# Two cross-attention layers with a ternary and a ReLU feed-forward

A Trainium2 kernel in raw Bass, and a series of changes to it. Each change is traced through the code, then its result is given.

The kernel takes 2048 rows in eight units of 256 and runs attention layer 0, a ternary feed-forward, attention layer 1 and an expert feed-forward, with layer norms between them. Each engine has its own instruction stream, written as one Python function, and units move through software-pipelined slots indexed by `s`. The tensor engine does projections, scores and transposes, the scalar engine exponentials and high fp16 halves, the vector engine low halves and statistics, and the pool engine constants, normalisation and the low halves of the probabilities. Order comes from explicit semaphores, among them one per kind of result in each `Stage`, `c_pool` and `c_dve` for links within an engine, and `s_const`, which counts the constants in the order in which the pool builds them. Buffers such as `xn`, `lns`, `p32` and `ph` rotate through two or four slots, which count waits protect.

## The inputs

The reference program's inputs, by name, type and shape:

~~~text
x: float32 [2, 1024, 256]
ctx_1024: float32 [2, 77, 256]
fside_BxSxS2_0: float32 [2, 1024, 77]
g_xattn: float32 [2]
g_ffn: float32 [2]
L0_xattn_w_q: float32 [256, 256]
L0_xattn_w_k: float32 [256, 256]
L0_xattn_w_v: float32 [256, 256]
L0_xattn_w_o: float32 [256, 256]
L0_ffn_w1: float32 [1024, 256]
L0_ffn_w2: float32 [256, 1024]
L1_xattn_Wq: float32 [256, 256]
L1_xattn_bq: float32 [256]
L1_xattn_Wk: float32 [256, 256]
L1_xattn_bk: float32 [256]
L1_xattn_Wv: float32 [256, 256]
L1_xattn_bv: float32 [256]
L1_xattn_Wo: float32 [256, 256]
L1_xattn_bo: float32 [256]
L1_xattn_distance_scaling: float32 []
L1_ffn_router_w: float32 [8, 256]
L1_ffn_router_b: float32 [8]
L1_ffn_w1: float32 [8, 256, 1024]
L1_ffn_b1: float32 [8, 1024]
L1_ffn_w2: float32 [8, 1024, 256]
L1_ffn_b2: float32 [8, 256]
L1_ffn_gamma: float32 [256]
L1_ffn_beta: float32 [256]
~~~

## The kernel

This version passes the check below. Parts that the changes do not touch are left out, as marked.

~~~python
import numpy as np
from contextlib import ExitStack
import concourse.bass as bass
from concourse import mybir
F32, F16 = mybir.dt.float32, mybir.dt.float16
ALU = mybir.AluOpType
ACT = mybir.ActivationFunctionType
AX = mybir.AxisListType
B, S, D, H, KEYS, HID = 2, 1024, 256, 16, 77, 1024
HD = D // H
N = B * S
NT = N // 128
UR = 256
NU = N // UR
UPB = NU // B
DK = D // 128
FK = HID // 128
HH = H // 2
TPH = 5
KR = -(-HH * KEYS // TPH)
KC = KR * TPH
VW = HD + 1
VH0 = [t * KR // KEYS for t in range(TPH)]
VHN = [min(HH, ((t + 1) * KR - 1) // KEYS + 1) - VH0[t] for t in range(TPH)]
SLOTS = max(VHN)
M0 = 128 - 2 * H
SX = 16.0
SW = 16.0
SY = SX * SW
SK = 16.0
SSC = SY * SK / HD ** -0.5
SM = 1024.0
SV = 64.0
SONE = SV / SX
SHIFT = 8.0
MAGIC = 1.5 * 2.0 ** 23
EPS = 1e-5
def build(nc, io):
    es = ExitStack()
    with es:
        def sb(name, shape, dt=F32):
            return es.enter_context(nc.sbuf_tensor(name, shape, dt))
        def sem(name):
            return es.enter_context(nc.semaphore(name))
        id32 = sb("id32", [128, 128])
        id16 = sb("id16", [128, 128], F16)
        idm = sb("idm", [128, 128], F16)
        ones32 = sb("ones32", [128, 128])
        hmask = sb("hmask", [128, HH], F16)
        selm = sb("selm", [128, 2, KC], F16)
        sel, mind = selm[0:KEYS, 0, :], selm[M0:, :, :]
        vm = sb("vm", [KR, TPH, SLOTS])
        xs = sb("xs", [128, NT, D])
# ... lines 54 to 77 left out
        NSC = 5
# ... lines 79 to 107 left out
        oT = [sb(f"oT_{p}", [128, 2, DK, UR], F16) for p in ("hi", "lo")]
        xn = sb("xn", [128, 2, 2, D]); xnk = tw_raw[:, :, :].rearrange("p a (t d) -> p (a t) d", d=D)
        xq = sb("xq", [128, 2, 2, D], F16)
        st = sb("st", [128, 4, 2, 6]); mv = sb("mv", [128, 4, 2, 2]); lns = sb("lns", [128, 4, 6, 2])
# ... lines 112 to 119 left out
        def psum(name, banks):
            return es.enter_context(nc.psum_tensor(name, [128, banks, 512], F32))
# ... lines 122 to 125 left out
        def hps(n):
            return (psD2, psR)[n % 2][:, :, :].rearrange("p b c -> p (b c)")
        def hTps(j):
            return psBE[:, j, :][:, :].bitcast(F16)[:, 0:FK * 128].rearrange("p (c r) -> p c r", c=FK)
        def eps_(n):
            return (psD2[:, 0, :], psD2[:, 1, :], psQ, psT[1])[n % 4]
# ... lines 132 to 136 left out
        d_out = [sem(f"d_out{i}") for i in (0, 1)]
        s_const = sem("s_const")
        s_gate = sem("s_gate"); s_gsc = sem("s_gsc")
        s_abs = sem("s_abs"); s_wsp = sem("s_wsp"); s_ws = sem("s_ws"); s_tw = sem("s_tw"); s_tr = sem("s_tr")
# ... lines 141 to 149 left out
            def __init__(self, tag, names):
                self.s = {n: sem(f"{n}_{tag}") for n in names.split()}
            def __getitem__(self, n):
                return self.s[n]
        A = [Stage(f"a{l}", "pq pm pmT psc ppv poT pwo pxT qhi qlo mx ms mTc exp phi plo norm oTh oTl res app xn q1 xTh xTl")
             for l in (0, 1)]
        F = Stage("f0", "pm1 phT pm2 pxT gelu amax q1 hq hTc res xn xb xTh xTl")
        E = Stage("f1", "pm1 pm2 relu hlo y xgb xb out")
        L0 = Stage("l0", "xn pxT xTh xTl")
        C_ONES, C_ID, C_HMASK, C_SEL, C_VM, C_MIND, C_ID16, C_IDM = range(1, 9)
        def ge(eng, s, n):
            if n > 0:
                eng.wait_ge(s, n)
        def parts(tile, u):
            return [t[:, :, u * UR:(u + 1) * UR] for t in tile]
# ... lines 165 to 185 left out
            for u in range(NU):
                sp.wait_ge(E["out"], u + 1)
                sp.dma_start(io["out"][u * UR:(u + 1) * UR, :].rearrange("(t p) d -> p t d", p=128),
                             y32[:, u % 2, :, :]).then_inc(d_out[u % 2], 16)
            for i in (0, 1):
                sp.wait_ge(d_out[i], 16 * NU // 2)
        @block.gpsimd
        def _(pool):
            def link(i):
                n_pool[0] += 1
                i.then_inc(c_pool, 1)
                pool.wait_ge(c_pool, n_pool[0])
            def diag(t, v):
                link(nc.gpsimd.memset(t[:, :], 0.0))
                nc.gpsimd.affine_select(out=t[:, :], in_=t[:, :], compare_op=ALU.not_equal, fill=v, base=0,
                                        pattern=[[-1, 128]], channel_multiplier=1).then_inc(s_const, 1)
            def keys_low(l):
                pool.wait_ge(s_ks, l + 1)
                for c in range(DK):
                    for b in range(B):
                        i = nc.gpsimd.tensor_tensor(
                            kt[1][:, c, b, 0:HH * KEYS].rearrange("p (h k) -> p h k", h=HH),
                            ksp[1][:, c:c + 1, b * KEYS:(b + 1) * KEYS].to_broadcast([128, HH, KEYS]),
                            hmask[:, :].unsqueeze(2).to_broadcast([128, HH, KEYS]), ALU.mult)
                i.then_inc(s_ktl, 1)
            def rsqrt(n):
                pool.wait_ge(s_var, n + 1)
                nc.gpsimd.tensor_tensor(lns[:, n % 4, 1, :], lns[:, n % 4, 0, :], mhalf[:, :], ALU.pow).then_inc(s_rs, 1)
            def normalise(n, out, u, scale):
                rsqrt(n)
                g = lns[:, n % 4, :, :]
                pool.wait_ge(s_rs, n + 1)
                link(nc.gpsimd.tensor_tensor(g[:, 2, :], g[:, 1, :], g[:, 1, :], ALU.mult))
                link(nc.gpsimd.tensor_tensor(g[:, 3, :], g[:, 0, :], g[:, 2, :], ALU.mult))
                link(nc.gpsimd.tensor_scalar(g[:, 4, :], g[:, 3, :], -0.5 * scale, 1.5 * scale, ALU.mult, ALU.add))
                link(nc.gpsimd.tensor_tensor(g[:, 5, :], g[:, 4, :], g[:, 1, :], ALU.mult))
                link(nc.gpsimd.tensor_tensor(out, xs[:, 2 * u:2 * u + 2, :],
                                             mv[:, n % 4, :, 0:1].to_broadcast([128, 2, D]), ALU.subtract))
                return nc.gpsimd.tensor_tensor(out, out, g[:, 5, :].unsqueeze(2).to_broadcast([128, 2, D]), ALU.mult)
            nc.gpsimd.memset(epsc[:, 1:2], 1e-9)
            nc.gpsimd.memset(epsc[:, 3:4], MAGIC)
            link(nc.gpsimd.memset(mhalf[:, :], -0.5))
            nc.gpsimd.memset(ones32[:, :], 1.0).then_inc(s_const, 1)
            diag(id32, 1.0)
            link(nc.gpsimd.memset(hmask[:, :], 1.0))
            link(nc.gpsimd.affine_select(out=hmask[:, :], in_=hmask[:, :], compare_op=ALU.is_ge, fill=0.0, base=0,
                                         pattern=[[-HD, HH]], channel_multiplier=1))
            nc.gpsimd.affine_select(out=hmask[:, :], in_=hmask[:, :], compare_op=ALU.is_ge, fill=0.0, base=HD - 1,
                                    pattern=[[HD, HH]], channel_multiplier=-1).then_inc(s_const, 1)
            rsqrt(0)
            link(nc.gpsimd.memset(selm[:, :, :], 0.0))
            selv = sel[:, 0:HH * KEYS].rearrange("p (h k) -> p h k", h=HH)
            link(nc.gpsimd.affine_select(out=selv, in_=selv, compare_op=ALU.not_equal, fill=SM, base=0,
                                         pattern=[[0, HH], [-1, KEYS]], channel_multiplier=1))
            rsqrt(1)
            for p in (0, 1):
                nc.gpsimd.memset(kt[p][:, :, :, HH * KEYS:KC], 0.0)
            nc.gpsimd.memset(vsp[0][:, :, D:D + HD], 0.0)
            nc.gpsimd.memset(vsp[1][:, :, D:D + HD], 0.0).then_inc(s_const, 1)
            link(nc.gpsimd.memset(vm[:, :, :], 1.0 / SM))
            for t in range(TPH):
                v = vm[:, t, :]
                at = KR * t - KEYS * VH0[t]
                link(nc.gpsimd.affine_select(out=v, in_=v, compare_op=ALU.is_ge, fill=0.0, base=at,
                                             pattern=[[-KEYS, SLOTS]], channel_multiplier=1))
                i = nc.gpsimd.affine_select(out=v, in_=v, compare_op=ALU.is_ge, fill=0.0, base=KEYS - 1 - at,
                                            pattern=[[KEYS, SLOTS]], channel_multiplier=-1)
                if t < TPH - 1:
                    link(i)
            i.then_inc(s_const, 1)
            for u in (2, 3):
                pool.wait_ge(L0["pxT"], u - 1)
                normalise(u, xn[:, u % 2, :, :], u, SX).then_inc(L0["xn"], 1)
            keys_low(0)
            selv = selm[0:KEYS, 1, 0:HH * KEYS].rearrange("p (h k) -> p h k", h=HH)
            link(nc.gpsimd.affine_select(out=selv, in_=selv, compare_op=ALU.not_equal, fill=SM, base=0,
                                         pattern=[[0, HH], [-1, KEYS]], channel_multiplier=1))
            for hf in (0, 1):
                v = selm[:, hf, 0:HH * KEYS].rearrange("p (h k) -> p h k", h=HH)
                for part in (0, 1):
                    i = nc.gpsimd.affine_select(out=v, in_=v, compare_op=ALU.not_equal, fill=-SM,
                                                base=-(M0 + HH * hf + H * part), pattern=[[-1, HH], [0, KEYS]],
                                                channel_multiplier=1)
                    if (hf, part) != (1, 1):
                        link(i)
            i.then_inc(s_const, 1)
            diag(id16, 1.0)
            diag(idm, SM)
            def plo_unit(l, u):
                a = A[l]
                for r in range(5):
                    n = 5 * u + r
                    pool.wait_ge(a["phi"], n + 1)
                    ge(pool, a["ppv"], 2 * (u - 1))
                    nc.gpsimd.tensor_tensor(pl[:, u % 2, 2 * r:2 * r + 2, :], p32[:, n % 4, :, :],
                                            ph[:, u % 2, 2 * r:2 * r + 2, :], ALU.subtract).then_inc(a["plo"], 1)
            for s in range(NU + 3):
                if 1 <= s < 3:
                    for u in (2 * s + 2, 2 * s + 3):
                        pool.wait_ge(L0["pxT"], u - 1)
                        normalise(u, xn[:, u % 2, :, :], u, SX).then_inc(L0["xn"], 1)
                if 0 <= s - 1 < NU:
                    plo_unit(0, s - 1)
                u = s - 3
                if 0 <= u < NU:
                    if u == 0:
                        pool.wait_ge(L0["pxT"], NU)
                    ge(pool, A[0]["xn"], 2 * u - 2)
                    normalise(NU + u, xn[:, u % 2, :, :], u, 1.0).then_inc(A[0]["app"], 1)
            pool.wait_ge(s_gsc, 3)
            for u in range(NU):
                if u == 0:
                    pool.wait_ge(A[0]["xn"], 2 * NU)
                if u == 3:
                    pool.wait_ge(A[0]["psc"], 5 * NU)
                    keys_low(1)
                ge(pool, F["pxT"], u - 1)
                normalise(2 * NU + u, xn[:, u % 2, :, :], u, SX).then_inc(F["xn"], 1)
                nc.gpsimd.tensor_tensor(xs[:, 2 * u:2 * u + 2, :], xs[:, 2 * u:2 * u + 2, :],
                                        orow[:, 0:1, :].to_broadcast([128, 2, D]), ALU.add).then_inc(F["xb"], 1)
            pool.wait_ge(s_tw, 8)
            for s in range(NU + 3):
                if 0 <= s - 1 < NU:
                    plo_unit(1, s - 1)
                u = s - 3
                if 0 <= u < NU:
                    normalise(3 * NU + u, xnk[:, 2 * u:2 * u + 2, :], u, SX).then_inc(A[1]["xn"], 1)
            for u in range(NU):
                pool.wait_ge(A[1]["res"], u + 1)
                ge(pool, E["out"], u - 1)
                for j in (0, 1):
                    i = nc.gpsimd.tensor_tensor(xgb[:, u % 2, j, :], xs[:, 2 * u + j, :], gb[:, :], ALU.add)
                i.then_inc(E["xgb"], 1)
                pool.wait_ge(A[1]["pxT"], u + 1)
                nc.gpsimd.tensor_tensor(xnk[:, 2 * u:2 * u + 2, :], xnk[:, 2 * u:2 * u + 2, :],
                                        orow[:, 1:2, :].to_broadcast([128, 2, D]), ALU.add).then_inc(E["xb"], 1)
                rsqrt(4 * NU + u)
        @block.scalar
        def _(act):
            a_ = nc.scalar.activation
            for o, name in ((bc[:, 0:2], "g_xattn"), (bc[:, 2:4], "g_ffn"), (bc[:, 4:5], "dscale"),
                            (bc[:, NSC:NSC + D], "gamma"), (bc[:, NSC + D:], "beta"), (orow[:, 0, :], "bo"), (orow[:, 1, :], "b2")):
                act.dma_start(o, io[name].to_broadcast([128, o.shape[1]])).then_inc(d_row, 16)
            act.dma_start(bq_c[:, :], io["bq"]).then_inc(d_col, 16)
            act.dma_start(bk_c[:, :], io["bk"]).then_inc(d_col, 16)
            act.dma_start(b1_c[:, :], io["b1"]).then_inc(d_col, 16)
            act.dma_start(bv_r[:, :], io["bv"]).then_inc(d_col, 16)
            def tables_kv(l):
                act.wait_ge(s_kp, l + 1)
                ge(act, s_ks, l)
                for c in range(DK):
                    src = psQ[:, c * 256:c * 256 + B * KEYS]
                    if l == 0:
                        i = a_(k32[:, c, :], src, ACT.Copy, scale=SK)
                    else:
                        i = a_(k32[:, c, :], src, ACT.Identity, scale=SK, bias=bks[:, c:c + 1])
                i.then_inc(s_k32, 1)
                act.wait_ge(s_vp, l + 1)
                ge(act, s_v, l)
                a_(v32[:, :, :], psT[1][0:KEYS, :].rearrange("p (b d) -> p b d", b=B), ACT.Copy, scale=SV).then_inc(s_v32, 1)
            def xT_hi(stage, u, bank=psT[1]):
                act.wait_ge(stage["pxT"], u + 1)
                a_(xT[0][:, :, u * UR:(u + 1) * UR], bank[:, :].rearrange("p (c r) -> p c r", c=DK),
                   ACT.Copy).then_inc(stage["xTh"], 1)
            act.wait_ge(s_const, C_ONES)
            a_(epsc[:, 0:1], epsc[:, 1:2], ACT.Copy)
            tables_kv(0)
            for u in (0, 1):
                w = "qo"[u]
                act.wait_ge(d_w[0, w], 16)
                a_(whl[0, w][0][:, :, :], wraw[0, w][:, :, :], ACT.Copy, scale=SW).then_inc(s_sph, 1)
                xT_hi(L0, u, psT[u])
            act.wait_ge(d_row, 16 * 7)
            a_(gate[:, :], bc[:, 0:4], ACT.Tanh).then_inc(s_gate, 1)
            def setup(s, r):
                if s < 3 and r == (2 if s == 0 else 4):
                    xT_hi(L0, 2 * s + 2, psT[0])
                if s == 0 and r in (0, 2):
                    act.wait_ge(d_dist, 32)
                    t, b_ = ((distN, epsc[:, 1:2]), (distT, epsc[0:KEYS, 1:2]))[r // 2]
                    a_(t, t, ACT.Ln, bias=b_).then_inc(s_ln, 1)
                if s == 1 and r in (1, 3):
                    k = r // 3
                    raw, w, d = ((tw1_raw, tw1, d_tw1), (tw2_raw, tw2, d_tw2))[k]
                    act.wait_ge(d, 16)
                    a_(w[:, :, :], raw[:, :, :], ACT.Abs, accum_out=wsum[:, k:k + 1]).then_inc(s_abs, 1)
                if s in (3, 4) and r in (1, 2, 4, 5):
                    i = {1: 0, 2: 1, 4: 2, 5: 3}[r]
                    if s == 3 and i == 0:
                        act.wait_ge(s_ws, 1)
                        act.wait_ge(s_const, C_IDM)
                    k = s - 3
                    raw = tw_raw[:, k, i * 512:(i + 1) * 512]
                    a_(raw, raw, ACT.Identity, scale=wrs[:, k:k + 1], bias=epsc[:, 3:4]).then_inc(s_tr, 1)
                t = slice(r // 3 * NT // 2, (r // 3 + 1) * NT // 2)
                c = slice(r // 3 * N // 2, (r // 3 + 1) * N // 2)
                if s == 5 and r in (1, 4):
                    act.wait_ge(s_ln, 2)
                    act.wait_ge(s_gsc, 3)
                    a_(bN[:, t, :], distN[:, t, :], ACT.Copy, scale=dcol[:, 0:1])
                if s == 6 and r in (1, 4):
                    act.wait_ge(s_bm, 1)
                    a_(bT[0][:, c], distT[:, c], ACT.Copy, scale=dcol[0:KEYS, 0:1]).then_inc(s_bt, 1)
                if s in (4, 5) and r == 3:
                    w = "qo"[s - 4]
                    act.wait_ge(d_w[1, w], 16)
                    a_(whl[1, w][0][:, :, :], wraw[1, w][:, :, :], ACT.Copy, scale=SW).then_inc(s_sph, 1)
            def expert_weights(s, r):
                raw, w, d = ((ew1_raw, ew1, d_ew1), (ew2_raw, ew2, d_ew2))[s - 2]
                if r == 1:
                    act.wait_ge(d, 16)
                n = w[0].shape[1] // 2
                i = r // 3
                a_(w[0][:, i * n:(i + 1) * n, :], raw[:, i * n:(i + 1) * n, :], ACT.Copy, scale=SW).then_inc(s_sph, 1)
            def attn_slot(l, s):
                a = A[l]
                u = s - 1
                if 0 <= u < NU:
                    act.wait_ge(a["pmT"], u + 1)
                    ge(act, a["psc"], 5 * (u - 1))
                    o = mT[M0:, u % 2, :] if l == 0 else bmT[M0:, u * UR:(u + 1) * UR]
                    a_(o, psT[1][0:2 * H, 0:UR // 2].bitcast(F16), ACT.Copy).then_inc(a["mTc"], 1)
                u = s
                if u < NU:
                    act.wait_ge(a["pq"], u + 1)
                    ge(act, a["psc"], 5 * (u - 1))
                    for c in range(DK):
                        if l == 0:
                            i = a_(q[0][:, u % 2, c, :], psQ[:, c * UR:(c + 1) * UR], ACT.Copy)
                        else:
                            i = a_(q[0][:, u % 2, c, :], psQ[:, c * UR:(c + 1) * UR], ACT.Identity, bias=bqs[:, c:c + 1])
                    i.then_inc(a["qhi"], 1)
                for r in range(6):
                    if l == 0:
                        setup(s, r)
                    if l == 1 and s in (2, 3) and r in (1, 4):
                        expert_weights(s, r)
                    u = s - 3
                    if r == 2 and 0 <= u < NU:
                        act.wait_ge(a["poT"], u + 1)
                        ge(act, a["pwo"], u - 1)
                        a_(oT[0][:, u % 2, :, :], psT[0][:, :].rearrange("p (c r) -> p c r", c=DK),
                           ACT.Copy).then_inc(a["oTh"], 1)
                    u = s - 1
                    n = 5 * u + r
                    if r < 5 and 0 <= u < NU:
                        act.wait_ge(a["psc"], n + 1)
                        ge(act, a["plo"], n - 3)
                        a_(p32[:, n % 4, :, :], psD[n % 2][0:KR, :].rearrange("p (t r) -> p t r", t=2),
                           ACT.Exp, scale=1.0 / SSC).then_inc(a["exp"], 1)
                    if r > 0 and 0 <= u < NU:
                        n -= 1
                        act.wait_ge(a["exp"], n + 1)
                        ge(act, a["ppv"], 2 * (u - 1))
                        a_(ph[:, u % 2, 2 * r - 2:2 * r, :], p32[:, n % 4, :, :], ACT.Copy).then_inc(a["phi"], 1)
                    if r == 2 and l == 0 and s > NU:
                        ternary_first(s - NU - 1)
                    if r in (0, 2) and l == 1 and NU < s < NU + 3:
                        expert_hidden(s - NU - 1, (r, r + 1))
                    u = s - 5
                    if r == 1 and l == 0 and 0 <= u < NU:
                        act.wait_ge(a["xn"], 2 * u + 1)
                        for j in (0, 1):
                            i = a_(xn[:, u % 2, j, :], xn[:, u % 2, j, :], ACT.Identity, scale=am[:, 2, j:j + 1],
                                   bias=epsc[:, 3:4])
                        i.then_inc(a["q1"], 1)
                u = s - 5
                if 0 <= u < NU:
                    if l == 0:
                        act.wait_ge(a["pxT"], u + 1)
                        a_(xT[0][:, :, u * UR:(u + 1) * UR],
                           psT[0][:, 0:256].bitcast(F16).rearrange("p (c r) -> p c r", c=DK),
# ... lines 458 to 479 left out
            def ternary_second(s):
                f = F
                u = s
                if u < NU:
                    for j in (0, 1):
                        n = 2 * u + j
                        act.wait_ge(f["amax"], u + 1)
                        ge(act, f["hq"], n - 1)
                        a_(hq1[:, j, :], h32[:, j, :], ACT.Identity, scale=ham[:, 2, j:j + 1], bias=epsc[:, 3:4]).then_inc(f["q1"], 1)
                u = s - 4
                if 0 <= u < NU:
                    xT_hi(f, u, psT[0])
            def ternary_slot(s):
                ternary_first(s)
                ternary_second(s)
# ... lines 495 to 507 left out
            for s in range(NU + 1):
                attn_slot(0, s)
                if s < 3:
                    xT_hi(L0, 2 * s + 3, psT[0])
                if s == NU:
                    tables_kv(1)
# ... lines 514 to 534 left out
        def _(dve):
            v = nc.vector
            def link(i):
                n_dve[0] += 1
                i.then_inc(c_dve, 1)
                dve.wait_ge(c_dve, n_dve[0])
            def stats(n, src, eps=EPS):
                for j in (0, 1):
                    i = v.bn_stats(st[:, n % 4, j, :], src[:, j, :])
                link(i)
                for j in (0, 1):
                    i = v.bn_aggr(mv[:, n % 4, j, :], st[:, n % 4, j, :])
                link(i)
                v.tensor_scalar(lns[:, n % 4, 0, :], mv[:, n % 4, :, 1], eps, None, ALU.add).then_inc(s_var, 1)
            def refine(n, scale):
                g = lns[:, n % 4, :, :]
                dve.wait_ge(s_rs, n + 1)
                link(v.tensor_tensor(g[:, 2, :], g[:, 1, :], g[:, 1, :], ALU.mult))
                link(v.tensor_tensor(g[:, 3, :], g[:, 0, :], g[:, 2, :], ALU.mult))
                link(v.tensor_scalar(g[:, 4, :], g[:, 3, :], -0.5 * scale, 1.5 * scale, ALU.mult, ALU.add))
                link(v.tensor_tensor(g[:, 5, :], g[:, 4, :], g[:, 1, :], ALU.mult))
                return g[:, 5, :]
            def apply(n, out, src, r):
                for j in (0, 1):
                    i = v.tensor_scalar(out[:, j, :], src[:, j, :], mv[:, n % 4, j, 0:1], r[:, j:j + 1],
                                        ALU.subtract, ALU.mult)
                return i
            def xT_lo(stage, u, bank=psT[1]):
                dve.wait_ge(stage["xTh"], u + 1)
                v.tensor_tensor(xT[1][:, :, u * UR:(u + 1) * UR], bank[:, :].rearrange("p (c r) -> p c r", c=DK),
                                xT[0][:, :, u * UR:(u + 1) * UR], ALU.subtract).then_inc(stage["xTl"], 1)
            def split_keys(l):
                dve.wait_ge(s_k32, l + 1)
                ge(dve, s_ktl, l)
                link(v.tensor_copy(ksp[0][:, :, :], k32[:, :, :]))
                v.tensor_tensor(ksp[1][:, :, :], k32[:, :, :], ksp[0][:, :, :], ALU.subtract).then_inc(s_ks, 1)
            def keys_high(l, i):
                c, b = divmod(i, B)
                if l == 1 and i == 0:
                    dve.wait_ge(A[0]["psc"], 5 * NU)
                v.tensor_tensor(kt[0][:, c, b, 0:HH * KEYS].rearrange("p (h k) -> p h k", h=HH),
                                ksp[0][:, c:c + 1, b * KEYS:(b + 1) * KEYS].to_broadcast([128, HH, KEYS]),
                                hmask[:, :].unsqueeze(2).to_broadcast([128, HH, KEYS]), ALU.mult).then_inc(s_kt, 1)
            def tables_v(l, step):
                if step == 0:
# ... lines 580 to 590 left out
                i.then_inc(s_vo, 1)
                v.tensor_scalar(vo[:, b, hf, :, :, HD], vm[:, :, :], SM * SONE, None, ALU.mult).then_inc(s_vo, 1)
            def ln0_stats(u):
                dve.wait_ge(d_x[u], 16)
                stats(u, xs[:, 2 * u:2 * u + 2, :])
            def ln0_apply(u, r):
                ge(dve, L0["pxT"], u - 1)
                apply(u, xn[:, u % 2, :, :], xs[:, 2 * u:2 * u + 2, :], r).then_inc(L0["xn"], 1)
            def split_low(k, raw, hl):
                dve.wait_ge(s_sph, k)
                v.scalar_tensor_tensor(hl[1][:, :, :], raw[:, :, :], SW, hl[0][:, :, :],
                                       ALU.mult, ALU.subtract).then_inc(s_spl, 1)
            v.memset(bmT[64:128, :], 0.0).then_inc(s_bm, 1)
            ln0_stats(0)
            ln0_stats(1)
            ln0_apply(0, refine(0, SX))
            ln0_apply(1, refine(1, SX))
            ln0_stats(2)
            dve.wait_ge(s_const, C_HMASK)
            split_keys(0)
            xT_lo(L0, 0, psT[0])
            split_low(1, wraw[0, "q"], whl[0, "q"])
            ln0_stats(3)
            for i in range(4):
                keys_high(0, i)
            xT_lo(L0, 1, psT[1])
            def ln0_steps(s, r):
                u = 2 * s + 2 + r // 3
                if r % 3 == 2 and u + 2 < NU:
                    ln0_stats(u + 2)
                if r == (3 if s == 0 else 5):
                    xT_lo(L0, 2 * s + 2, psT[0])
            def small_columns(r):
                if r == 0:
# ... lines 625 to 629 left out
                    v.tensor_scalar(bks[:, :], bk_c[:, :], SK, None, ALU.mult)
                    v.tensor_scalar(b1s[:, :], b1_c[:, :], SX, None, ALU.mult)
                    link(v.tensor_scalar(dcol[:, :], bc[:, 4:5], -1.0, None, ALU.mult))
                    link(v.tensor_tensor(dcol[:, :], dcol[:, :], bc[:, 4:5], ALU.max))
                    v.tensor_scalar(dcol[:, :], dcol[:, :], -SX, None, ALU.mult).then_inc(s_gsc, 1)
                if r == 2:
                    v.tensor_scalar(gg[:, :], bc[:, NSC:NSC + D], gate[:, 3:4], None, ALU.mult)
                    v.tensor_scalar(gb[:, :], bc[:, NSC + D:], gate[:, 3:4], None, ALU.mult).then_inc(s_gsc, 1)
                if r == 5:
                    v.tensor_scalar(orow[:, 0, :], orow[:, 0, :], gate[:, 1:2], None, ALU.mult)
                    v.tensor_scalar(orow[:, 1, :], orow[:, 1, :], SX, None, ALU.mult).then_inc(s_gsc, 1)
            def ternary_scales():
                dve.wait_ge(s_wsp, 1)
                link(v.tensor_scalar(ws[:, :], psG[:, 0:2], 1.0 / (D * HID), EPS, ALU.mult, ALU.max))
                v.tensor_scalar(ws127[:, :], ws[:, :], 1.0 / 127.0, None, ALU.mult)
                v.reciprocal(wrs[:, :], ws[:, :]).then_inc(s_ws, 1)
            def ternary_round(k, i):
                raw, w = [t[:, :, :].rearrange("p c n -> p (c n)")[:, i * 512:(i + 1) * 512]
                          for t in ((tw1_raw, tw1), (tw2_raw, tw2))[k]]
                dve.wait_ge(s_tr, 4 * k + i + 1)
                link(v.tensor_scalar(raw, raw, MAGIC, 1.0, ALU.subtract, ALU.min))
                v.tensor_scalar(w, raw, -1.0, None, ALU.max).then_inc(s_tw, 1)
            def bias_low(i):
                c = slice(i * N // 2, (i + 1) * N // 2)
                dve.wait_ge(s_bt, i + 1)
                v.scalar_tensor_tensor(bT[1][:, c], distT[:, c], dcol[0:KEYS, 0:1], bT[0][:, c], ALU.mult,
                                       ALU.subtract).then_inc(s_bias, 1)
            def expert_weights_low(k, i):
                raw, w = ((ew1_raw, ew1), (ew2_raw, ew2))[k]
                c = slice(i * w[0].shape[1] // 2, (i + 1) * w[0].shape[1] // 2)
                dve.wait_ge(s_sph, 4 + 2 * k + i + 1)
                v.scalar_tensor_tensor(w[1][:, c, :], raw[:, c, :], SW, w[0][:, c, :], ALU.mult,
                                       ALU.subtract).then_inc(s_spl, 1)
            def quantise(l, u, step):
                a = A[l]
                if step == 0:
                    dve.wait_ge(a["app"], u + 1)
                    link(v.tensor_reduce(am[:, 0, :], xn[:, u % 2, :, :], AX.X, ALU.max, apply_absolute_value=True))
                    link(v.tensor_scalar(am[:, 1, :], am[:, 0, :], EPS, None, ALU.max))
                    link(v.reciprocal(am[:, 3, :], am[:, 1, :]))
                    ge(dve, a["q1"], u)
                    v.tensor_scalar(dq1[:, 2 * u:2 * u + 2], am[:, 1, :], ws127[:, 0:1], None, ALU.mult)
                    v.tensor_scalar(am[:, 2, :], am[:, 3, :], 127.0, None, ALU.mult).then_inc(a["xn"], 1)
                else:
                    dve.wait_ge(a["q1"], u + 1)
                    ge(dve, a["pxT"], u - 1)
                    v.tensor_scalar(xq[:, u % 2, :, :], xn[:, u % 2, :, :], MAGIC, None, ALU.subtract).then_inc(a["xn"], 1)
            def later_stages(l, s):
                if l == 0 and 4 <= s < 8:
                    for i in (0, 1):
                        ternary_round(*divmod(2 * (s - 4) + i, 4))
                if l == 0 and s in (5, 6):
                    split_low(s - 2, wraw[1, "qo"[s - 5]], whl[1, "qo"[s - 5]])
                if l == 0 and s in (6, 7):
                    bias_low(s - 6)
                if l == 1 and 3 <= s < 7:
                    expert_weights_low(*divmod(s - 3, 2))
            def attn_slot(l, s, ln):
# ... lines 688 to 698 left out
                for r in range(6):
# ... lines 700 to 724 left out
                    if s == 1 and 1 <= r < 5:
                        if l == 0 and r == 1:
                            dve.wait_ge(s_const, C_VM)
                        tables_v(l, r)
                u = s
                if u < NU:
                    dve.wait_ge(a["mx"], 6 * u + 6)
                    ge(dve, a["pmT"], u - 1)
                    link(v.tensor_scalar(m32[:, :, :], mx[:, u % 2, :, :], 1.0 / SM, -SHIFT * SSC / SM, ALU.mult, ALU.add))
                    link(v.tensor_copy(mhl[:, u % 2, :, 0:H], m32[:, :, :]))
                    v.tensor_tensor(mhl[:, u % 2, :, H:2 * H], m32[:, :, :], mhl[:, u % 2, :, 0:H], ALU.subtract).then_inc(a["ms"], 1)
# ... lines 736 to 798 left out
            def ternary_slot(s):
                ternary_first(s)
                ternary_second(s)
            def expert_hidden(u, steps=range(4)):
                e = E
                dve.wait_ge(A[1]["ppv"], min(2 * (NU - 1 + u), 2 * NU))
                for r in steps:
                    n = 4 * u + r
                    dve.wait_ge(e["relu"], n + 1)
                    ge(dve, e["pm2"], u - 1)
                    link(v.tensor_copy(ehT[0][:, u % 2, 2 * r:2 * r + 2, :], eh32[:, n % 4, :, :]))
                    v.tensor_tensor(ehT[1][:, u % 2, 2 * r:2 * r + 2, :], eh32[:, n % 4, :, :],
                                    ehT[0][:, u % 2, 2 * r:2 * r + 2, :], ALU.subtract).then_inc(e["hlo"], 1)
            def expert_out(u):
# ... lines 813 to 817 left out
                ge(dve, d_out[u % 2], 16 * (u // 2))
                v.scalar_tensor_tensor(y, xnk[:, 2 * u:2 * u + 2, :], SY / SX, psG[:, :].rearrange("p (j d) -> p j d", j=2),
                                       ALU.mult, ALU.add).then_inc(e["y"], 1)
                dve.wait_ge(e["y"], u + 1)
# ... lines 822 to 827 left out
            for s in range(NU + 1):
                attn_slot(0, s, NU)
                if s < 3:
                    xT_lo(L0, 2 * s + 3, psT[0])
                if s == 0:
                    split_low(2, wraw[0, "o"], whl[0, "o"])
# ... lines 834 to 871 left out
        def _(pe):
            mm, tr = nc.tensor.matmul, nc.tensor.transpose
            def x_transposes(src, done, bank=psT[1]):
                for j in (0, 1):
                    for c in range(DK):
                        i = tr(bank[:, c * UR + j * 128:c * UR + j * 128 + 128], src[:, j, c * 128:(c + 1) * 128], id32[:, :])
                i.then_inc(done, 1)
# ... lines 879 to 900 left out
            def tables_vo(l, k):
# ... lines 902 to 908 left out
                for p in (0, 1):
                    for t in range(TPH):
                        h0 = hf * HH + VH0[t]
                        i = mm(psG[0:KR, p * 240 + t * 48:p * 240 + t * 48 + 48], sel[:, t * KR:(t + 1) * KR],
                               vsp[p][:, b, h0 * HD:(h0 + SLOTS) * HD], start=(p == 0 and t == 0), stop=(p == 1 and t == TPH - 1))
                i.then_inc(s_vop, 1)
            def ln0_transposes(u):
                pe.wait_ge(L0["xn"], u + 1)
                if u == 1:
                    pe.wait_ge(s_v32, 1)
                if u > 1:
                    pe.wait_ge(L0["xTh"], u)
                    pe.wait_ge(L0["xTl"], u)
                x_transposes(xn[:, u % 2, :, :], L0["pxT"], psT[1] if u == 1 else psT[0])
            tables_kv(0)
            pe.wait_ge(s_const, C_ID)
            ln0_transposes(0)
            ln0_transposes(1)
            def scores(l, u, r):
# ... lines 928 to 938 left out
                for k in (0, 1):
# ... lines 940 to 944 left out
                    else:
                        mm(o, selm[:, hf, c], bmT[:, u * UR:(u + 1) * UR], start=(k == 0), stop=False)
                        mm(o, sel[:, c], bT[1][:, u * UR:(u + 1) * UR], start=False, stop=False)
                    mm(o, kt[0][:, hf, b, c], q[0][:, u % 2, hf, :], start=False, stop=False)
# ... lines 949 to 951 left out
            def maxima(l, u, r):
# ... lines 953 to 964 left out
                if l == 1:
                    mm(psBE[:, n % 2, 0:hn * KEYS], idm[:, :],
                       bN[:, 2 * u + j:2 * u + j + 1, :].to_broadcast([128, hn, KEYS]), start=True, stop=False)
                    first = False
# ... lines 969 to 973 left out
            def values(l, u):
# ... lines 975 to 980 left out
                for j in (0, 1):
                    rows_ = slice(j * 128, (j + 1) * 128)
                    for hf in (0, 1):
                        for t in range(TPH):
                            h0, hn = hf * HH + VH0[t], VHN[t]
                            o = psBE[:, j, h0 * VW:(h0 + hn) * VW]
                            ov = o.rearrange("p (s c) -> p s c", c=VW)
# ... lines 988 to 1010 left out
            def queries(l, u):
                a = A[l]
                ge(pe, a["qhi"], u)
                ge(pe, a["qlo"], u)
                xh, xl = parts(xT, u)
                w = whl[l, "q"]
                for c in range(DK):
                    for k in range(DK):
                        for x_, w_ in ((xh, 0), (xl, 0), (xh, 1)):
                            i = mm(psQ[:, c * UR:(c + 1) * UR], w[w_][:, k, c * 128:(c + 1) * 128], x_[:, k, :],
                                   start=(c == 0 and k == 0 and x_ is xh and w_ == 0), stop=(c == k == DK - 1 and w_ == 1))
                i.then_inc(a["pq"], 1)
            def input_transposed(l, u):
# ... lines 1024 to 1027 left out
                ge(pe, a["oTl"], min(s - 2, NU))
                pe.wait_ge(a["xn"], (2 if l == 0 else 1) * (u + 1))
                ge(pe, a["xTh"], u)
                if l == 1:
                    ge(pe, a["xTl"], u)
                if l == 0:
                    for j in (0, 1):
                        for c in range(DK):
                            i = tr(psT[0][:, (c * UR + j * 128) // 2:(c * UR + j * 128) // 2 + 64].bitcast(F16),
                                   xq[:, u % 2, j, c * 128:(c + 1) * 128], id16[:, :])
                    i.then_inc(a["pxT"], 1)
                else:
                    x_transposes(xnk[:, 2 * u:2 * u + 2, :], a["pxT"], psT[0])
            def outputs_transposed(l, u):
                a = A[l]
                if not 0 <= u < NU:
                    return
                if u == 0:
                    pe.wait_ge((L0, F)[l]["xTl"], NU)
                pe.wait_ge(a["norm"], 2 * u + 2)
                ge(pe, a["xTh"], u - 2)
# ... lines 1049 to 1057 left out
            def attn_slot(l, s):
                a = A[l]
                u = s - 1
                if 0 <= u < NU:
                    pe.wait_ge(a["ms"], u + 1)
                    ge(pe, a["mTc"], u)
                    if l == 0 and u == 0:
                        pe.wait_ge(s_const, C_ID16)
                        pe.wait_ge(L0["xTl"], 2)
                    for j in (0, 1):
                        i = tr(psT[1][0:2 * H, j * 64:(j + 1) * 64].bitcast(F16), mhl[:, u % 2, j, :], id16[:, :])
# ... lines 1069 to 1097 left out
            def before(l, u):
                pe.wait_ge((L0, F)[l]["xTl"], u + 1)
                if u == 0:
                    pe.wait_ge(s_spl, (1, 4)[l])
                    if l == 0:
                        pe.wait_ge(s_k32, 1)
                    if l == 1:
                        pe.wait_ge(s_const, C_IDM)
                        pe.wait_ge(s_bias, 2)
                        pe.wait_ge(F["hTc"], 2 * NU)
# ... lines 1108 to 1144 left out
            def ternary_second(s):
# ... lines 1146 to 1156 left out
                if 0 <= u < NU:
                    pe.wait_ge(f["xn"], u + 1)
                    if u == 0:
                        pe.wait_ge(A[0]["xTh"], NU)
                    ge(pe, f["xTh"], u)
                    ge(pe, f["xTl"], u)
                    x_transposes(xn[:, u % 2, :, :], f["pxT"], psT[0])
            def ternary_slot(s):
                ternary_first(s)
                ternary_second(s)
# ... lines 1167 to 1231 left out
_OUT = ((B, S, D), "float32")
def kernel(**inputs):
# ... lines 1234 to 1254 left out
    io = {k: nc.dram_tensor(f"in_{k}", v.shape, mybir.dt.from_np(v.dtype), kind="ExternalInput").ap()
          for k, v in arrays.items()}
    io["out"] = nc.dram_tensor("out_0", (N, D), F32, kind="ExternalOutput").ap()
# ... lines 1258 to 1261 left out
~~~

## The check

Each version is built for the chip and then run in the instruction-level simulator with its race detector on. The run must end, and the outputs must be finite and agree with the reference within bounds. A version can fail by a data race (a PSUM bank conflict among them), a semaphore race, a deadlock, NaN or inf, wrong values, a read of memory that it has not written, or a refusal by the build. The simulator fills memory that was never written with NaN and refuses most reads of bytes that still belong to an earlier tile.

## Change 1, to the kernel above

~~~diff
--- before.py
+++ after.py
@@ -253,13 +253,6 @@
                 if t < TPH - 1:
                     link(i)
             i.then_inc(s_const, 1)
-            for u in (2, 3):
-                pool.wait_ge(L0["pxT"], u - 1)
-                normalise(u, xn[:, u % 2, :, :], u, SX).then_inc(L0["xn"], 1)
-            keys_low(0)
-            selv = selm[0:KEYS, 1, 0:HH * KEYS].rearrange("p (h k) -> p h k", h=HH)
-            link(nc.gpsimd.affine_select(out=selv, in_=selv, compare_op=ALU.not_equal, fill=SM, base=0,
-                                         pattern=[[0, HH], [-1, KEYS]], channel_multiplier=1))
             for hf in (0, 1):
                 v = selm[:, hf, 0:HH * KEYS].rearrange("p (h k) -> p h k", h=HH)
                 for part in (0, 1):
@@ -270,7 +263,10 @@
                         link(i)
             i.then_inc(s_const, 1)
             diag(id16, 1.0)
-            diag(idm, SM)
+            for u in (2, 3):
+                pool.wait_ge(L0["pxT"], u - 1)
+                normalise(u, xn[:, u % 2, :, :], u, SX).then_inc(L0["xn"], 1)
+            keys_low(0)
             def plo_unit(l, u):
                 a = A[l]
                 for r in range(5):
@@ -286,6 +282,11 @@
                         normalise(u, xn[:, u % 2, :, :], u, SX).then_inc(L0["xn"], 1)
                 if 0 <= s - 1 < NU:
                     plo_unit(0, s - 1)
+                if s == 3:
+                    selv = selm[0:KEYS, 1, 0:HH * KEYS].rearrange("p (h k) -> p h k", h=HH)
+                    link(nc.gpsimd.affine_select(out=selv, in_=selv, compare_op=ALU.not_equal, fill=SM, base=0,
+                                                 pattern=[[0, HH], [-1, KEYS]], channel_multiplier=1))
+                    diag(idm, SM)
                 u = s - 3
                 if 0 <= u < NU:
                     if u == 0:
@@ -373,7 +374,6 @@
                     i = {1: 0, 2: 1, 4: 2, 5: 3}[r]
                     if s == 3 and i == 0:
                         act.wait_ge(s_ws, 1)
-                        act.wait_ge(s_const, C_IDM)
                     k = s - 3
                     raw = tw_raw[:, k, i * 512:(i + 1) * 512]
                     a_(raw, raw, ACT.Identity, scale=wrs[:, k:k + 1], bias=epsc[:, 3:4]).then_inc(s_tr, 1)
~~~

The change moves the `-SM` fills of `selm` and `diag(id16, 1.0)` ahead of units 2 and 3 on the pool queue, defers the second-half `SM` fill and `diag(idm, SM)` to step 3, and drops the scalar wait on `C_IDM`. Two things are to be checked: whether every reader of `idm` and `selm[0:KEYS, 1]` is ordered after the deferred writes, and whether step 3's `plo_unit(0, 2)` depends on nothing behind `C_IDM`.

`before` holds layer 1 on the tensor engine at `pe.wait_ge(s_const, C_IDM)`, which is 8. The printed reads `idm[:, :]`, under `if l == 1`, and `selm[:, hf, c]`, beside `bmT`, belong to that layer. Ahead of the loop the pool counts seven: `ones32`, `id32`, `hmask`, `vsp`, `vm`, the `-SM` fills, `id16`. The eighth comes from `diag(idm, SM)`, queued behind the linked `SM` fill. By the Trainium skill (GPSIMD Engine Reference) a core starts an instruction after finishing its share of the one before, so 8 covers both writes. The `-SM` fills set rows 96 to 127 and keep rows 0 to 76, so their order does not change `selm`; `mind` starts at row 96 and `sel` is half 0.

`plo_unit(0, 2)` waits for `phi` 11 to 15 and `ppv` 2. The scalar engine issues `phi` 11 in `attn_slot(0, 3)` at `r == 1`, after `setup(3, 1)`, whose scaling, which reads `tw_raw`, `wrs` and `epsc` but not `idm`, now waits for `s_ws` alone. The tensor engine's wait for 8 stands under `if l == 1`, past layer 0's `ppv`. The pool therefore reaches `diag(idm, SM)`.

Verdict: it passes the check.

Result: the version passed the check.

## Change 2, on top of change 1

~~~diff
--- before.py
+++ after.py
@@ -253,6 +253,8 @@
                 if t < TPH - 1:
                     link(i)
             i.then_inc(s_const, 1)
+            pool.wait_ge(L0["pxT"], 1)
+            normalise(2, xn[:, 0, :, :], 2, SX).then_inc(L0["xn"], 1)
             for hf in (0, 1):
                 v = selm[:, hf, 0:HH * KEYS].rearrange("p (h k) -> p h k", h=HH)
                 for part in (0, 1):
@@ -263,9 +265,8 @@
                         link(i)
             i.then_inc(s_const, 1)
             diag(id16, 1.0)
-            for u in (2, 3):
-                pool.wait_ge(L0["pxT"], u - 1)
-                normalise(u, xn[:, u % 2, :, :], u, SX).then_inc(L0["xn"], 1)
+            pool.wait_ge(L0["pxT"], 2)
+            normalise(3, xn[:, 1, :, :], 3, SX).then_inc(L0["xn"], 1)
             keys_low(0)
             def plo_unit(l, u):
                 a = A[l]
~~~

The change splits the pool loop over units 2 and 3, placing `normalise(2, ...)` before the `-SM` fills of `selm` and `normalise(3, ...)` after `diag(id16, 1.0)`. Two things are to be checked: whether the `L0["pxT"]` waits of 1 and 2 free the `xn` slots being written, and whether `L0["xn"]`, `s_rs` and `s_const` still rise in the order their waiters assume.

Unit 2 writes `xn[:, 0, :, :]`, which last held unit 0, and unit 3 writes `xn[:, 1, :, :]`, which held unit 1. `ln0_transposes(0)` and `ln0_transposes(1)` read those slots, and `x_transposes` raises `L0["pxT"]` to 1 and 2 on its last transpose. The waits of 1 and 2 therefore stand for finished reads of exactly the slot being overwritten.

`L0["xn"]` gets 1 and 2 from `ln0_apply(0, ...)` and `ln0_apply(1, ...)`, then 3 and 4 from the two pool calls, still in unit order. `s_rs` gets 1 and 2 from `rsqrt(0)` and `rsqrt(1)`, then 3 and 4, so each `pool.wait_ge(s_rs, n + 1)` names its own `pow`. `s_const` stands at 5 after `vm`, 6 after the `-SM` fills, 7 after `id16`, and 8 at step 3, which matches `C_MIND`, `C_ID16` and `C_IDM`. Count 6 now stands behind `normalise(2, ...)`, whose needs are `s_var` 3 and `L0["pxT"]` 1. `ln0_transposes(0)` itself waits for `L0["xn"]` 1 alone, after the wait for `C_ID`, which is 2; in the kernel above count 6 already stood behind both units, so no circle forms.

Verdict: it passes the check.

Result: the version passed the check.

## Change 3, to the kernel above

~~~diff
--- before.py
+++ after.py
@@ -373,7 +373,6 @@
                     i = {1: 0, 2: 1, 4: 2, 5: 3}[r]
                     if s == 3 and i == 0:
                         act.wait_ge(s_ws, 1)
-                        act.wait_ge(s_const, C_IDM)
                     k = s - 3
                     raw = tw_raw[:, k, i * 512:(i + 1) * 512]
                     a_(raw, raw, ACT.Identity, scale=wrs[:, k:k + 1], bias=epsc[:, 3:4]).then_inc(s_tr, 1)
~~~

The change removes the scalar engine's wait for `C_IDM` on `s_const` before the first ternary weight scaling in `setup`. Two things are to be checked: whether `tw_raw`, `wrs` and `epsc[:, 3:4]` are ordered before that activation by other waits, and whether the tensor engine's own wait in `before` covers its reads of `idm` and the second half of `selm`.

The scaling reads `tw_raw`, `wrs[:, k:k + 1]` and `epsc[:, 3:4]`. In `setup` at `s == 1` the scalar engine already waits `act.wait_ge(d, 16)` for both raw weights and reads them with `ACT.Abs`. `wrs` comes from `v.reciprocal(wrs[:, :], ws[:, :]).then_inc(s_ws, 1)`, and `act.wait_ge(s_ws, 1)` stays. The pool sets `epsc[:, 3:4]` ahead of the `ones32` memset that raises `s_const` to 1, and the scalar engine's first wait is `act.wait_ge(s_const, C_ONES)`. The Q7 cores each work in order, so that count covers the bias. None of the three operands is `idm`, whose select gave the eighth count.

On the pool queue the second-half `SM` fill is linked, the `-SM` fills give count 6, `id16` gives 7 and `diag(idm, SM)` gives 8. For layer 1 `before` keeps its own `pe.wait_ge(s_const, C_IDM)`, and the reads `idm[:, :]` and `selm[:, hf, c]` with `bmT` are layer 1 reads. Count 8 includes every pool write to both tiles, so the tensor engine never relied on the scalar wait for them.

Verdict: it passes the check.

Result: the version passed the check.

## Change 4, on top of change 1

~~~diff
--- before.py
+++ after.py
@@ -253,6 +253,13 @@
                 if t < TPH - 1:
                     link(i)
             i.then_inc(s_const, 1)
+            for u in (2, 3):
+                pool.wait_ge(L0["pxT"], u - 1)
+                normalise(u, xn[:, u % 2, :, :], u, SX).then_inc(L0["xn"], 1)
+            keys_low(0)
+            selv = selm[0:KEYS, 1, 0:HH * KEYS].rearrange("p (h k) -> p h k", h=HH)
+            link(nc.gpsimd.affine_select(out=selv, in_=selv, compare_op=ALU.not_equal, fill=SM, base=0,
+                                         pattern=[[0, HH], [-1, KEYS]], channel_multiplier=1))
             for hf in (0, 1):
                 v = selm[:, hf, 0:HH * KEYS].rearrange("p (h k) -> p h k", h=HH)
                 for part in (0, 1):
@@ -263,10 +270,7 @@
                         link(i)
             i.then_inc(s_const, 1)
             diag(id16, 1.0)
-            for u in (2, 3):
-                pool.wait_ge(L0["pxT"], u - 1)
-                normalise(u, xn[:, u % 2, :, :], u, SX).then_inc(L0["xn"], 1)
-            keys_low(0)
+            diag(idm, SM)
             def plo_unit(l, u):
                 a = A[l]
                 for r in range(5):
@@ -374,6 +378,7 @@
                     i = {1: 0, 2: 1, 4: 2, 5: 3}[r]
                     if s == 3 and i == 0:
                         act.wait_ge(s_ws, 1)
+                        act.wait_ge(s_const, C_IDM)
                     k = s - 3
                     raw = tw_raw[:, k, i * 512:(i + 1) * 512]
                     a_(raw, raw, ACT.Identity, scale=wrs[:, k:k + 1], bias=epsc[:, 3:4]).then_inc(s_tr, 1)
~~~

The change restores the pool setup order with `diag(idm, SM)` before the loop and the scalar wait on `C_IDM`, leaving the step-3 block that fills `selm[0:KEYS, 1]` and builds `idm` in place. Two things are to be checked: whether the step-3 rewrites are ordered before the tensor engine reads `idm` and `selm`, and whether `s_const` reaches `C_IDM` without needing scalar work behind that wait.

Step 3 clears `idm` and rebuilds it, raising `s_const` to 9, although `before` asks only for 8. That function also waits for `F["xTl"]` 1. `xT_lo` raises it after `xTh`, `xT_hi` raises that after `pxT`, and the transposes follow `pe.wait_ge(f["xn"], u + 1)`. The pool first raises `F["xn"]` in `normalise(2 * NU + u, ...)`, after the whole loop and so behind step 3. Since, by the Trainium skill (GPSIMD Engine Reference), each core finishes its share before starting the next instruction, both rewrites have landed by then. The fill touches rows 0 to 76 of half 1, while layer 0's `mind` starts at row 96 and `sel` is half 0.

Count 8 now comes from `diag(idm, SM)` ahead of the loop. The pool's waits on other engines up to there are `s_var` to 4, `L0["pxT"]` 1 and 2, and `s_ks` 1. The scalar work behind them is `tables_kv(0)`, the first weight split and `xT_hi(L0, u, psT[u])`, all issued before `attn_slot(0, 0)`. The scalar wait in step 3 therefore meets a count that needs nothing queued after it.

Verdict: it passes the check.

Result: the version passed the check.

## Change 5, on top of change 2

~~~diff
--- before.py
+++ after.py
@@ -375,6 +375,7 @@
                     i = {1: 0, 2: 1, 4: 2, 5: 3}[r]
                     if s == 3 and i == 0:
                         act.wait_ge(s_ws, 1)
+                        act.wait_ge(s_const, C_IDM)
                     k = s - 3
                     raw = tw_raw[:, k, i * 512:(i + 1) * 512]
                     a_(raw, raw, ACT.Identity, scale=wrs[:, k:k + 1], bias=epsc[:, 3:4]).then_inc(s_tr, 1)
~~~

The change adds a scalar wait for `C_IDM` on `s_const` in `setup` at step 3, before the first ternary weight scaling, while the pool builds `idm` in its own step 3. Two things are to be checked: whether the pool reaches `diag(idm, SM)` without `A[0]["phi"]` counts that the scalar engine produces after this wait, and whether `s_const` counts exactly eight increments by then.

In its step 3 the pool runs `plo_unit(0, s - 1)`, that is unit 2, before the `if s == 3:` block. Its first trip has `n = 10` and waits `pool.wait_ge(a["phi"], n + 1)`, which is 11. The scalar engine raises `phi` five times in `attn_slot(0, 1)` and five times in `attn_slot(0, 2)`, so 10 exist. In `attn_slot(0, 3)` the trip `r == 0` issues only an exponential. At `r == 1` the call `setup(s, r)` comes first, and the copy that gives `phi` 11 follows it in the same trip. The new wait sits inside that call.

On `s_const` the pool has counted `ones32`, `id32`, `hmask`, `vsp`, `vm`, the `-SM` fills and `id16`, which is seven. The eighth is the select in `diag(idm, SM)`, inside the block behind `plo_unit(0, 2)`.

The circle is closed: the scalar engine holds at `s_const` 8 with `phi` at 10, the pool holds at `phi` 11 with `s_const` at 7, and each needs an instruction queued behind the other's wait.

Verdict: it deadlocks.

Result: the version deadlocked.

~~~text
DeadlockException: Deadlock detected!
simulate(): machine quiescent with 45 timeline(s) still parked — deadlock:
  core 0 I-1041: parked on SemWait { wait: SyncWait { sync_type: semaphore, id: 126, ant_name: Some("s_const"), wait_mode: sem_ge_imm, wait_value: Some(8), wait_reg: None }, receive_overhead_ns: 8 }
  core 0 I-1043: parked on DeviceAcquire { device: Engine { engine: Activation, component: WAIT_STAGE }, role: OTHER, parts: DeviceParts { mask: 65535, mode: 0 } }
  core 0 I-2197: parked on SemWait { wait: SyncWait { sync_type: semaphore, id: 171, ant_name: Some("oTh_a0"), wait_mode: sem_ge_imm, wait_value: Some(1), wait_reg: None }, receive_overhead_ns: 7 }
  core 0 I-2199: parked on DeviceAcquire { device: Engine { engine: DVE, component: WAIT_STAGE }, role: OTHER, parts: DeviceParts { mask: 65535, mode: 0 } }
[cut]
~~~

## Change 6, to the kernel above

~~~diff
--- before.py
+++ after.py
@@ -270,7 +270,9 @@
                         link(i)
             i.then_inc(s_const, 1)
             diag(id16, 1.0)
-            diag(idm, SM)
+            pool.wait_ge(L0["pxT"], 2)
+            normalise(3, xn[:, 1, :, :], 3, SX).then_inc(L0["xn"], 1)
+            keys_low(0)
             def plo_unit(l, u):
                 a = A[l]
                 for r in range(5):
~~~

The change replaces `diag(idm, SM)` in the pool setup with a wait on `L0["pxT"]`, a `normalise(3, ...)` and a `keys_low(0)`, keeping the earlier calls for unit 3 and layer 0. Two things are to be checked: whether `s_const` reaches `C_IDM` for the scalar and tensor waits, and whether each count of `L0["xn"]`, `s_rs` and `s_ktl` still stands for the work its waiter expects.

The pool's increments of `s_const` are now `ones32`, `id32`, `hmask`, `vsp`, `vm`, the `-SM` fills and `id16`, seven in all. The scalar engine at step 3 and `before` for layer 1 both wait for 8, so both would stall. That fault is met second: the scalar engine needs `plo` 1 in `attn_slot(0, 1)`, and the pool gives it only after the inserted code.

`s_rs` stands at 4 after the first `normalise(3, ...)`. The inserted call runs `rsqrt(3)` again, whose `pow` rewrites `lns[:, 3, 1, :]` and raises `s_rs` to 5 on completion. The next wait, `pool.wait_ge(s_rs, n + 1)`, asks for 4, which the first call supplied. The multiply `g[:, 2, :]` from `g[:, 1, :]` therefore reads the slot while nothing awaited covers the second `pow`: a race on `lns`.

By the Trainium skill (GPSIMD Engine Reference) one core serves the same partitions of both instructions in turn, so this read breaks the check's rule without the cross-core hazard that the page describes; the missing eighth count would stall a chip.

Verdict: it fails with a data race.

Result: the version failed with a data race.

~~~text
RaceCondition: Single-core race (core 0)
READ(lns) without proper synchronization with prior op WRITE(lns) which is Pool instruction #59, but this READ is only synchronized with Pool instructions through #57.
Prior Instruction I-208 :  PL TensorTensor wait:S[s_var]>=4 out=[dt.float32@lns_set+38:[[48, 128], [1, 2]]] in=[dt.float32@lns_set+36:[[48, 128], [1, 2]], dt.float32@mhalf_set:[[2, 128], [1, 2]]] op=AluOpType.pow  update:S[s_rs]++1
Current Instruction I-210 :  PL TensorTensor wait:S[s_rs]>=4 out=[dt.float32@lns_set+40:[[48, 128], [1, 2]]] in=[dt.float32@lns_set+38:[[48, 128], [1, 2]], dt.float32@lns_set+38:[[48, 128], [1, 2]]] op=AluOpType.mult  update:S[c_pool]++1
~~~
